# A change to a kernel

A Trainium2 kernel in raw Bass. Each change is traced through the code before it is run; then its result is given, and at the end why.

## The inputs

From the reference program:

~~~python
kernel_name = 'mk_conv_preact_d1_conv_nhwc256_90a124'
_drawn_inputs = setup_inputs
def setup_inputs(seed: int = 0):
    np.random.seed(seed)
    _w = jnp.asarray
    def _rec_inputs():
        import jax
        import jax.numpy as jnp
        _gk = jax.random.key(seed)
        x = -0.0003929 + 0.9999 * jax.random.normal(jax.random.fold_in(_gk, 1), (16, 64, 64, 256), jnp.float32)
        return x
    x = _rec_inputs()
    def _L0_conv_setup():
        import jax, jax.numpy as jnp
        import numpy as np
        B, H, W, C = (16, 64, 64, 256)
        key = jax.random.key(seed)
        k1, k2, k3 = jax.random.split(key, 3)
        x = jax.random.normal(k1, (B, H, W, C), dtype=jnp.float32)
        W_qkv = jax.random.normal(k2, (C, 3 * C), dtype=jnp.float32) / np.sqrt(C)
        W_out = jax.random.normal(k3, (C, C), dtype=jnp.float32) / np.sqrt(C)
        b_out = jnp.zeros((C,), dtype=jnp.float32)
        return {'x': x, 'W_qkv': W_qkv, 'W_out': W_out, 'b_out': b_out}
    _L0_conv_all = _L0_conv_setup()
    _L0_conv_in = {k: v for k, v in _L0_conv_all.items() if k in ('W_qkv', 'W_out', 'b_out', )}
    del _L0_conv_all
    return {
        "x": x,
        "L0_conv_W_qkv": _L0_conv_in["W_qkv"],
        "L0_conv_W_out": _L0_conv_in["W_out"],
        "L0_conv_b_out": _L0_conv_in["b_out"],
    }
def setup_inputs(seed=0):
    import zlib
    import numpy as np
    out = dict(_drawn_inputs(seed))
    spreads = {'L0_conv_b_out': (0.0, 0.1)}
    factors = {}
    for name, (base, spread) in spreads.items():
        noise = np.random.default_rng([zlib.crc32(name.encode()), seed]).standard_normal(out[name].shape)
        drawn = base * np.exp(spread * noise) if base else spread * noise
        out[name] = jnp.asarray(drawn.astype(out[name].dtype))
    for name, factor in factors.items():
        out[name] = (out[name] * factor).astype(out[name].dtype)
    return out
~~~

## The kernel

This version passes the check below. Parts that the changes do not touch are left out, as marked.

~~~python
from contextlib import ExitStack
import concourse.bass as bass
from concourse import mybir
ALU = mybir.AluOpType
ACT = mybir.ActivationFunctionType
AX_X = mybir.AxisListType.X
F32 = mybir.dt.float32
F32R = mybir.dt.float32r
P = 128
GROUPS = 32
EPS = 1e-5
# ... lines 12 to 19 stand in the diff
    CB = C // P
    GC = C // GROUPS
    assert CB == 2 and NCH == 8 and P % GC == 0
    x_chunks = x.rearrange("b h w c -> (b h w) c").rearrange("(g p t) c -> g p (t c)", p=P, t=TILES)
    out_chunks = out.rearrange("b h w c -> (b h w) c").rearrange("(g p t) c -> g p (t c)", p=P, t=TILES)
    with ExitStack() as ctx:
        def sb(name, shape, dt=F32):
            return ctx.enter_context(nc.sbuf_tensor(name, shape, dt))
        def psum(name, shape):
            return ctx.enter_context(nc.psum_tensor(name, shape, F32))
        def sem(name):
            return ctx.enter_context(nc.semaphore(name))
        x_nat = sb("x_nat", [P, NCH, TILES * C])
        xt_hi = sb("xt_hi", [P, NCH + len(DOUBLED), CB, CH], F32R)
        xt_lo = sb("xt_lo", [P, NCH + len(DOUBLED), CB, CH], F32R)
        x_hi = sb("x_hi", [P, 2, TILES * C], F32R)
        x_lo = sb("x_lo", [P, 2, TILES * C], F32R)
# ... lines 37 to 39 left out
        o_stage = sb("o_stage", [P, 2, TILES * C])
# ... lines 41 to 44 left out
        wq_t = sb("wq_t", [P, CB, C])
# ... lines 46 to 48 left out
        b_tile = sb("b_tile", [P, C])
# ... lines 50 to 52 left out
        eye = [zero_eye[:, P:3 * P], zero_eye[:, 0:2 * P]]
        grp = sb("grp", [P, P])
        neg_half = sb("neg_half", [P, CB])
        bn = sb("bn", [P, CB, NCH, 6])
        mv = sb("mv", [P, CB, 2])
        wait_holder = sb("wait_holder", [P, 1])
        dev = sb("dev", [P, CB])
        dev2 = sb("dev2", [P, CB])
        var2 = sb("var2", [P, CB])
        neg_mean = sb("neg_mean", [P, CB])
        var_eps = sb("var_eps", [P, CB])
        rstd = sb("rstd", [P, CB])
        neg_mean_bc = sb("neg_mean_bc", [P, CB, P])
        wk_hi = sb("wk_hi", [P, CB, C], F32R)
        wk_lo = sb("wk_lo", [P, CB, C], F32R)
        wvo_r = sb("wvo_r", [P, CB, C])
        cmax = sb("cmax", [P, NCH, CB])
        neg_max = sb("neg_max", [P, NCH, CB])
        max_step = sb("max_step", [P, NCH, CB])
        alpha = sb("alpha", [P, NCH, CB])
        e_sum = sb("e_sum", [P, NCH, CB])
# ... lines 74 to 79 stand in the diff
        m_hi = sb("m_hi", [P, CB, C], F32R)
        m_lo = sb("m_lo", [P, CB, C], F32R)
        m_diff = u_sb
        wv_t = u_sb
        bias = sb("bias", [P, C])
# ... lines 85 to 91 stand in the diff
        filled = sem("filled")
        consts_ready = sem("consts_ready")
        bn_ready = sem("bn_ready")
        r_read = sem("r_read")
        setup_ps = sem("setup_ps")
        setup_sb = sem("setup_sb")
        xt_ps_ready = sem("xt_ps_ready")
        xt_hi_ready = sem("xt_hi_ready")
        xt_lo_ready = sem("xt_lo_ready")
        mv_ready = sem("mv_ready")
        mean_ps = sem("mean_ps")
        mean_read = sem("mean_read")
        dev2_ready = sem("dev2_ready")
        var2_ready = sem("var2_ready")
        var_ps = sem("var_ps")
# ... lines 107 to 110 left out
        scaled_ready = sem("scaled_ready")
# ... lines 112 to 115 left out
        alpha_ready = sem("alpha_ready")
        e_ready = sem("e_ready")
        et_ready = sem("et_ready")
        e_hi_ready = sem("e_hi_ready")
        e_lo_ready = sem("e_lo_ready")
        x_hi_ready = sem("x_hi_ready")
        x_lo_ready = sem("x_lo_ready")
        a_ready = sem("a_ready")
        a_added = sem("a_added")
# ... lines 125 to 130 stand in the diff
        m_ps = sem("m_ps")
        m_full_ready = sem("m_full_ready")
        m_hi_ready = sem("m_hi_ready")
        m_ready = sem("m_ready")
        m_diff_ready = sem("m_diff_ready")
        bias_ps = sem("bias_ps")
        bias_ready = sem("bias_ready")
        r_ready = sem("r_ready")
        o_ready = sem("o_ready")
        halves = ((0, 0), (0, 1), (1, 0))
        def slot(p, parity):
            return NCH + DOUBLED.index(p) if parity and p in DOUBLED else p
        def image_pairs(engine, period):
            with engine.Fori(0, (B - 2) // 2) as i:
                period(i * 2 + 1, 1)
                period(i * 2 + 2, 0)
# ... lines 147 to 153 stand in the diff
            for p in TURN_ORDER[1:]:
                sp.dma_start(x_nat[:, p, :], x_chunks[p]).then_inc(x_loaded[p], 16)
            def load(b, p):
                sp.wait_ge(x_lo_ready, b * NCH + (p + 1 - NCH))
                sp.dma_start(x_nat[:, p, :], x_chunks[bass.ds(b * NCH + p, 1)].rearrange(
                    "a p n -> (a p) n")).then_inc(x_loaded[p], 16)
            def store(b, p):
                sp.wait_ge(o_ready, b * NCH + (p + 1))
                sp.dma_start(out_chunks[bass.ds(b * NCH + p, 1)].rearrange("a p n -> (a p) n"),
# ... lines 163 to 182 stand in the diff
        @block.gpsimd
        def _(pool):
            nc.gpsimd.memset(ones[:], 1.0).then_inc(consts_ready, 1)
            nc.gpsimd.memset(neg_half[:], -0.5).then_inc(consts_ready, 1)
            nc.gpsimd.memset(zero_eye[:], 0.0).then_inc(filled, 1)
            pool.wait_ge(filled, 1)
            nc.gpsimd.affine_select(out=ident, in_=ident, compare_op=ALU.not_equal, fill=1.0, base=0,
                                    pattern=[[-1, P]], channel_multiplier=1).then_inc(consts_ready, 1)
            nc.gpsimd.memset(grp[:], 1.0 / GC).then_inc(filled, 1)
            pool.wait_ge(filled, 2)
            g3 = grp[:].rearrange("p (g i) -> p g i", i=GC)
# ... lines 194 to 196 left out
            nc.gpsimd.affine_select(out=g3, in_=g3, compare_op=ALU.is_ge, fill=0.0, base=GC - 1,
                                    pattern=[[GC, P // GC], [0, GC]], channel_multiplier=-1).then_inc(consts_ready, 1)
            def rstd_of(b):
                pool.wait_ge(var_eps_ready, b + 1)
                nc.gpsimd.tensor_tensor(rstd[:], var_eps[:], neg_half[:], ALU.pow).then_inc(rstd_ready, 1)
            def add_bias(b, p):
                pool.wait_ge(r_read, b * NCH + (p + 1))
                if p == 0:
                    pool.wait_ge(bias_ready, b + 1)
# ... lines 206 to 249 stand in the diff
                    for ws, xs in halves:
                        if j == 0 and d == 0 and ws == 1:
                            pe.wait_ge(wk_ready, b + 1)
                        for c in range(CB):
                            last = nc.tensor.matmul(ps_k[:, j % 2, d, :],
                                                    (wk_hi, wk_lo)[ws][:, c, d * P:(d + 1) * P],
                                                    (xt_hi, xt_lo)[xs][:, slot(j, parity), c, :],
                                                    start=(n == 0), stop=(n == 3 * CB - 1))
                            n += 1
                last.then_inc(k_ready, 1)
            def turn_e(b, j, h):
                for u in range(2):
                    t = 2 * h + u
                    for d in range(CB):
                        last = nc.tensor.transpose(ps_t[:, h, u * C + d * P:u * C + (d + 1) * P],
                                                   e_dn[:, j % 2, d, t * P:(t + 1) * P], ident)
                last.then_inc(et_ready, 1)
            def gather(b, j, h):
                pe.wait_ge(e_lo_ready, b * (2 * NCH) + (2 * j + h + 1))
# ... lines 269 to 275 stand in the diff
                        for n, (es, xs) in enumerate(halves):
                            first = h == 0 and u == 0 and d == 0 and n == 0
                            final = h == 1 and u == 1 and n == 2
                            last = nc.tensor.matmul(ps_a[:, j % 2, d * C:(d + 1) * C],
                                                    (e_hi, e_lo)[es][:, h, u * C + d * P:u * C + (d + 1) * P],
                                                    (x_hi, x_lo)[xs][:, j % 2, t * C:(t + 1) * C],
                                                    start=first, stop=final, skip_group_check=True)
                if h == 1:
                    last.then_inc(a_ready, 1)
            def attend(b, parity, first):
                pe.wait_ge(wk_hi_ready, b + 1)
                pe.wait_ge(xt_lo_ready, b * NCH + NCH)
# ... lines 288 to 338 stand in the diff
                            pe.wait_ge(m_ready, b + 1)
                        for c in range(CB):
                            last = nc.tensor.matmul(ps_k[:, p % 2, t // 2, (t % 2) * C:(t % 2 + 1) * C],
                                                    (xt_hi, xt_lo)[xs][:, slot(p, parity), c, t * P:(t + 1) * P],
                                                    (m_hi, m_lo)[ms][:, c, :],
# ... lines 344 to 350 stand in the diff
                for n in range(CB):
                    for c in range(CB):
                        last = nc.tensor.transpose(
                            ps_k[:, i, n, c * P:(c + 1) * P],
# ... lines 355 to 361 stand in the diff
                    last = nc.tensor.matmul(ps_k[:, 0, c, 0:C], wv_t[:, e, c * P:(c + 1) * P], wo[:, e, :],
                                            start=(e == 0), stop=(e == CB - 1))
            last.then_inc(setup_ps, 1)
# ... lines 365 to 405 stand in the diff
            emit(B - 1, 1, 7)
        @block.scalar
# ... lines 408 to 414 stand in the diff
                nc.scalar.activation(e_hi[:, h, :], ps_t[:, h, :], ACT.Copy).then_inc(e_hi_ready, 1)
            def x_high(b, j):
                if j >= 2:
                    act.wait_ge(a_ready, b * NCH + (j - 1))
                nc.scalar.activation(x_hi[:, j % 2, :], x_nat[:, j, :], ACT.Copy).then_inc(x_hi_ready, 1)
            def exps(b, j):
                act.wait_ge(shift_ready, b * NCH + (j + 1))
                for d in range(CB):
                    last = nc.scalar.activation(e_dn[:, j % 2, d, :], ps_k[:, j % 2, d, :], ACT.Exp,
                                                bias=neg_max[:, j, d:d + 1], accum_out=e_sum[:, j, d:d + 1])
                last.then_inc(e_ready, 1)
# ... lines 426 to 432 stand in the diff
                    if j >= 1:
                        e_high(b, j - 1, 0)
# ... lines 435 to 440 stand in the diff
                act.wait_ge(r_ready, b * NCH + (p + 1))
                if not (first and p < 2):
                    act.wait_ge(stored[p % 2], b * (16 * NCH // 2) + 16 * (p // 2))
                nc.scalar.activation(o_stage[:, p % 2, :], ps_k[:, p % 2, :, :].rearrange("p g n -> p (g n)"),
                                     ACT.Copy).then_inc(r_read, 1)
            def period(b, parity, first=False, last=False):
# ... lines 447 to 488 stand in the diff
                turn_low(b, parity, n)
            def stats(b, parity):
                turn_stats(b, NCH - 1)
                dve.wait_ge(bn_ready, b + 1)
                nc.vector.memset(wait_holder[:], 0.0)
                for c in range(CB):
# ... lines 495 to 508 stand in the diff
                for c in range(CB):
                    last = nc.vector.tensor_scalar(wk_hi[:, c, :], wk[:, c, :], rstd[:, c:c + 1], None, ALU.mult)
                last.then_inc(wk_hi_ready, 1)
                dve.wait_ge(wk_hi_ready, b + 1)
                for c in range(CB):
                    last = nc.vector.scalar_tensor_tensor(out=wk_lo[:, c, :], in0=wk[:, c, :],
                                                          scalar=rstd[:, c:c + 1], in1=wk_hi[:, c, :].bitcast(F32),
                                                          op0=ALU.mult, op1=ALU.subtract)
                last.then_inc(wk_ready, 1)
                for c in range(CB):
                    nc.vector.tensor_scalar(wvo_r[:, c, :], wvo[:, c, :], rstd[:, c:c + 1], None, ALU.mult)
                    last = nc.vector.tensor_scalar(neg_mean_bc[:, c, :], ones[:], neg_mean[:, c:c + 1], None,
                                                   ALU.mult)
                last.then_inc(scaled_ready, 1)
            def chunk_max(b, j):
                dve.wait_ge(k_ready, b * NCH + (j + 1))
                nc.vector.tensor_reduce(cmax[:, j, :], ps_k[:, j % 2, :, :], AX_X, ALU.max).then_inc(cmax_ready, 1)
            def shift(b, j):
                dve.wait_ge(cmax_ready, b * NCH + (j + 1))
                if j == 0:
                    nc.vector.tensor_scalar(neg_max[:, 0, :], cmax[:, 0, :], -1.0, None,
                                            ALU.mult).then_inc(shift_ready, 1)
                    return
                nc.vector.scalar_tensor_tensor(out=neg_max[:, j, :], in0=cmax[:, j, :], scalar=-1.0,
                                               in1=neg_max[:, j - 1, :], op0=ALU.mult,
                                               op1=ALU.min).then_inc(shift_ready, 1)
                dve.wait_ge(shift_ready, b * NCH + (j + 1))
                nc.vector.tensor_tensor(max_step[:, j, :], neg_max[:, j, :], neg_max[:, j - 1, :],
                                        ALU.subtract).then_inc(step_ready, 1)
            def e_low(b, j, h):
# ... lines 539 to 563 stand in the diff
                                        ALU.subtract).then_inc(x_lo_ready, 1)
            def attend(b):
                for j in range(NCH):
                    chunk_max(b, j)
                    if j >= 1:
                        e_low(b, j - 1, 0)
                    shift(b, j)
                    if j >= 1:
                        e_low(b, j - 1, 1)
# ... lines 573 to 601 stand in the diff
                dve.wait_ge(m_full_ready, b + 1)
# ... lines 603 to 616 stand in the diff
            nc.vector.tensor_copy(wk[:], wqkv[:, :, C:2 * C]).then_inc(setup_sb, 1)
            dve.wait_ge(setup_ps, 3)
            nc.vector.tensor_copy(wvo[:], ps_k[:, 0, :, 0:C]).then_inc(setup_sb, 1)
            dve.wait_ge(setup_ps, 4)
            nc.vector.tensor_copy(wq_sum[:], ps_k[:, 1, 0, 0:C]).then_inc(setup_sb, 1)
            nc.vector.tensor_copy(b_tile[:], ps_k[:, 1, 1, 0:C]).then_inc(setup_sb, 1)
            dve.wait_ge(setup_sb, 6)
            for n in range(NCH - 1):
                turn(0, 0, n)
# ... lines 626 to 641 stand in the diff
            image_pairs(dve, period)
            period(B - 1, 1, last=True)
_INS = ["x", "L0_conv_W_qkv", "L0_conv_W_out", "L0_conv_b_out"]
def kernel(**inputs):
    import numpy as np
    import concourse.bacc as bacc
    from concourse.bass_utils import run_bass_kernel_spmd
    nc = bacc.Bacc("TRN2", target_bir_lowering=False, num_devices=1)
    arrays, args = {}, []
# ... lines 651 to 658 left out
~~~

## The check

Each version is built for the chip and then run in the instruction-level simulator with its race detector on. The run must end, and the outputs must be finite and agree with the reference within bounds. A version can fail by a data race, a semaphore race, a deadlock, NaN or inf, wrong values, a read of memory that it has not written, or a refusal by the build. The simulator fills memory that was never written with NaN and refuses most reads of bytes that still belong to an earlier tile. The race detector takes semaphore waits and drains, with what follows from them, as order. Queue order serves between TensorE's matmuls and transposes, except in the row-tile case below; on another engine it does not order a compute instruction's write after an earlier compute instruction's read, whatever the distance. It also counts as data races, when nothing orders them, two engines on one PSUM bank and 32-partition quadrant, reads included; two matmuls from different row tiles of one tiling mode into one bank and quadrant; and two Pool instructions in which different Q7 cores both read or both write the same 16 partitions, the cores being counted from each operand's start partition. A wait on an engine's compute instruction covers its earlier compute instructions. Most reads of SBUF or PSUM bytes last written under another tensor's name are refused, padding included.

## Change 1, to the kernel above

~~~diff
--- before.py
+++ after.py
@@ -12,8 +12,8 @@
 TILES = 4
 CH = TILES * P
 LATE = (6, 7)
-TURN_ORDER = (0, 4, 1, 5, 2, 3, 6, 7)
-DOUBLED = (0, 4, 5, 6, 7)
+TURN_ORDER = (4, 5, 6, 0, 7, 1, 2, 3)
+DOUBLED = (3, 4, 5, 6, 7)
 def build(nc: bass.Bass, x: bass.AP, w_qkv: bass.AP, w_out: bass.AP, b_out: bass.AP, out: bass.AP):
     B, H, W, C = x.shape
     NCH = H * W // CH
@@ -74,6 +74,7 @@
         z = sb("z", [P, CB])
         z_old = sb("z_old", [P, NCH, CB])
         rz = sb("rz", [P, CB])
+        alpha_rz = sb("alpha_rz", [P, CB])
         acc = sb("acc", [P, CB, C])
         u_sb = sb("u_sb", [P, CB, C])
         m_full = acc
@@ -85,7 +86,7 @@
         ps_k = psum("ps_k", [P, 2, CB, CH])
         ps_t = psum("ps_t", [P, 2, 2 * C])
         ps_a = psum("ps_a", [P, 2, CB * C])
-        ps_turn = (ps_t, ps_a)
+        ps_turn = [(ps_t, ps_a)[n in (2, 4, 6)] for n in range(NCH)]
         w_loaded = sem("w_loaded")
         x_loaded = [sem(f"x_loaded{p}") for p in range(NCH)]
         stored = [sem(f"stored{i}") for i in range(2)]
@@ -125,6 +126,8 @@
         z_old_ready = sem("z_old_ready")
         z_ready = sem("z_ready")
         rz_ready = sem("rz_ready")
+        alpha_rz_ready = sem("alpha_rz_ready")
+        a_scaled = sem("a_scaled")
         a_norm = sem("a_norm")
         u_ps = sem("u_ps")
         u_ready = sem("u_ready")
@@ -147,7 +150,8 @@
         block = ctx.enter_context(nc.Block())
         @block.sync
         def _(sp):
-            sp.dma_start(x_nat[:, 0, :], x_chunks[0]).then_inc(x_loaded[0], 16)
+            p0 = TURN_ORDER[0]
+            sp.dma_start(x_nat[:, p0, :], x_chunks[p0]).then_inc(x_loaded[p0], 16)
             sp.dma_start(wqkv, w_qkv.rearrange("(j p) n -> p j n", p=P)).then_inc(w_loaded, 16)
             sp.dma_start(wo, w_out.rearrange("(j p) n -> p j n", p=P)).then_inc(w_loaded, 16)
             sp.dma_start(b_row[:], b_out.rearrange("(a n) -> a n", a=1)).then_inc(w_loaded, 16)
@@ -163,20 +167,20 @@
                              o_stage[:, p % 2, :]).then_inc(stored[p % 2], 16)
             def period(b, parity, first=False, last=False):
                 if not first:
-                    store(b - 1, 4)
-                    store(b - 1, 5)
+                    for p in (3, 4, 5):
+                        store(b - 1, p)
                 if not last:
                     for p in range(NCH):
                         load(b + 1, p)
                 if not first:
                     for p in LATE:
                         store(b - 1, p)
-                for p in range(4):
+                for p in range(3):
                     store(b, p)
             period(0, 0, first=True)
             image_pairs(sp, period)
             period(B - 1, 1, last=True)
-            for p in range(4, NCH):
+            for p in range(3, NCH):
                 store(B - 1, p)
             for s in stored:
                 sp.wait_ge(s, 16 * B * NCH // 2)
@@ -206,44 +210,51 @@
                 o = o_stage[:, p % 2, :].rearrange("p (t c) -> p t c", t=TILES)
                 nc.gpsimd.tensor_tensor(o, o, bias[:].unsqueeze(1).broadcast_to([P, TILES, C]),
                                         ALU.add).then_inc(o_ready, 1)
+            def take_diff(b):
+                pool.wait_ge(m_full_ready, b + 1)
+                for i in range(CB):
+                    last = nc.gpsimd.tensor_tensor(m_diff[:, i, :], m_full[:, i, :], eye[i], ALU.subtract)
+                last.then_inc(m_diff_ready, 1)
             def period(b, parity, first=False, last=False):
                 if not first:
-                    for p in LATE:
+                    for p in (5, *LATE):
                         add_bias(b - 1, p)
-                for p in range(4):
+                take_diff(b)
+                for p in range(3):
                     add_bias(b, p)
                 if not last:
                     rstd_of(b + 1)
+                add_bias(b, 3)
                 add_bias(b, 4)
-                add_bias(b, 5)
             rstd_of(0)
             period(0, 0, first=True)
             image_pairs(pool, period)
             period(B - 1, 1, last=True)
-            for p in LATE:
+            for p in (5, *LATE):
                 add_bias(B - 1, p)
         @block.tensor
         def _(pe):
             def turn(b, parity, n, first=False):
                 p = TURN_ORDER[n]
-                to = ps_turn[n % 2]
+                to = ps_turn[n]
                 pe.wait_ge(x_loaded[p], b * 16 + 16)
-                if n >= 2:
+                if n == 1:
+                    pe.wait_ge(xt_lo_ready, b * NCH + 1)
+                elif n >= 3:
                     pe.wait_ge(xt_lo_ready, b * NCH + (n - 1))
-                elif n == 1 and not first:
-                    pe.wait_ge(bias_ready, b)
-                elif n == 0 and not first:
-                    pe.wait_ge(e_lo_ready, b * (2 * NCH))
+                elif n == 2 and not first:
+                    pe.wait_ge(m_full_ready, b)
                 for c in range(CB):
                     for t in range(TILES):
                         last = nc.tensor.transpose(to[:, c, t * P:(t + 1) * P],
                                                    x_nat[:, p, t * C + c * P:t * C + (c + 1) * P], ident)
                 last.then_inc(xt_ps_ready, 1)
-            def stats(b):
+            def stats_mean(b):
                 pe.wait_ge(mv_ready, b + 1)
-                nc.tensor.matmul(ps_t[:, 0, 0:CB], grp[:], mv[:, :, 0], start=True, stop=True).then_inc(mean_ps, 1)
+                nc.tensor.matmul(ps_a[:, 0, 0:CB], grp[:], mv[:, :, 0], start=True, stop=True).then_inc(mean_ps, 1)
+            def stats_var(b):
                 pe.wait_ge(var2_ready, b + 1)
-                nc.tensor.matmul(ps_t[:, 0, CB:2 * CB], grp[:], var2[:], start=True, stop=True).then_inc(var_ps, 1)
+                nc.tensor.matmul(ps_a[:, 1, 0:CB], grp[:], var2[:], start=True, stop=True).then_inc(var_ps, 1)
             def keys(b, parity, j):
                 for d in range(CB):
                     n = 0
@@ -269,7 +280,7 @@
                 if h == 0:
                     pe.wait_ge(x_lo_ready, b * NCH + (j + 1))
                     if j >= 2:
-                        pe.wait_ge(a_added, b * NCH + (j - 1))
+                        pe.wait_ge(a_added, b * (NCH - 1) + (j - 1))
                 for u in range(2):
                     t = 2 * h + u
                     for d in range(CB):
@@ -288,51 +299,56 @@
                 if not first:
                     pe.wait_ge(r_read, b * NCH - 3)
                 keys(b, parity, 0)
-                for j in range(NCH):
-                    if j + 1 < NCH:
-                        if j >= 1:
-                            pe.wait_ge(e_ready, b * NCH + j)
-                        elif not first:
-                            pe.wait_ge(r_read, b * NCH - 2)
-                        keys(b, parity, j + 1)
+                if not first:
+                    emit(b - 1, 1 - parity, 5)
+                pe.wait_ge(e_ready, b * NCH + 1)
+                turn_e(b, 0, 0)
+                turn_e(b, 0, 1)
+                if not first:
+                    pe.wait_ge(r_read, b * NCH - 2)
+                keys(b, parity, 1)
+                gather(b, 0, 0)
+                for j in range(1, NCH - 1):
+                    pe.wait_ge(e_ready, b * NCH + j)
+                    keys(b, parity, j + 1)
                     pe.wait_ge(e_ready, b * NCH + (j + 1))
-                    if j >= 1:
-                        pe.wait_ge(e_lo_ready, b * (2 * NCH) + (2 * j - 1))
+                    pe.wait_ge(e_lo_ready, b * (2 * NCH) + (2 * j - 1))
                     turn_e(b, j, 0)
-                    if j >= 1:
-                        gather(b, j - 1, 1)
+                    gather(b, j - 1, 1)
                     turn_e(b, j, 1)
                     gather(b, j, 0)
-                gather(b, NCH - 1, 1)
             def combine_u(b):
-                pe.wait_ge(a_norm, b + 1)
                 for c in range(CB):
                     for d in range(CB):
-                        last = nc.tensor.matmul(ps_a[:, 0, c * C:(c + 1) * C], acc[:, d, c * P:(c + 1) * P],
-                                                wq_t[:, d, :], start=(c == 0 and d == 0), stop=(d == CB - 1),
-                                                skip_group_check=True)
-                last.then_inc(u_ps, 1)
+                        if c == 0:
+                            pe.wait_ge(a_norm, b * CB + (d + 1))
+                        last = nc.tensor.matmul(ps_a[:, c, 0:C], acc[:, d, c * P:(c + 1) * P],
+                                                wq_t[:, d, :], start=(d == 0), stop=(d == CB - 1))
+                    last.then_inc(u_ps, 1)
             def combine_m(b):
+                pe.wait_ge(scaled_ready, b + 1)
                 pe.wait_ge(u_ready, b + 1)
-                pe.wait_ge(scaled_ready, b + 1)
                 for i in range(CB):
                     for c in range(CB):
-                        last = nc.tensor.matmul(ps_a[:, 1, i * C:(i + 1) * C], u_sb[:, c, i * P:(i + 1) * P],
-                                                wvo_r[:, c, :], start=(i == 0 and c == 0), stop=(c == CB - 1),
-                                                skip_group_check=True)
-                last.then_inc(m_ps, 1)
-            def bias_row(b):
+                        last = nc.tensor.matmul(ps_a[:, i, 0:C], u_sb[:, c, i * P:(i + 1) * P],
+                                                wvo_r[:, c, :], start=(c == 0), stop=(c == CB - 1))
+                    last.then_inc(m_ps, 1)
+            def bias_row(b, first):
                 pe.wait_ge(m_diff_ready, b + 1)
-                for c in range(CB):
-                    last = nc.tensor.matmul(ps_a[:, 0, 0:C], neg_mean_bc[:, c, :], m_diff[:, c, :],
+                if not first:
+                    pe.wait_ge(r_read, b * NCH)
+                for c in range(CB):
+                    last = nc.tensor.matmul(ps_k[:, 1, 0, 0:C], neg_mean_bc[:, c, :], m_diff[:, c, :],
                                             start=(c == 0), stop=(c == CB - 1))
                 last.then_inc(bias_ps, 1)
-            def emit(b, parity, p, first=False):
-                if p not in LATE and not (first and p < 2):
+            def emit(b, parity, p, parts=(0, 1), first=False):
+                if p not in (1, *LATE) and not (first and p == 0) and 0 in parts:
                     pe.wait_ge(r_read, b * NCH + (p - 1))
                 if p == 0:
                     pe.wait_ge(m_hi_ready, b + 1)
-                for t in range(TILES):
+                if p == 1 and 0 in parts:
+                    pe.wait_ge(bias_ready, b + 1)
+                for t in range(2 * parts[0], 2 * parts[-1] + 2):
                     n = 0
                     for ms, xs in halves:
                         if p == 0 and t == 0 and ms == 1:
@@ -344,7 +360,8 @@
                                                     start=(t % 2 == 0 and n == 0), stop=(n == 3 * CB - 1),
                                                     skip_group_check=True)
                             n += 1
-                last.then_inc(r_ready, 1)
+                if 1 in parts:
+                    last.then_inc(r_ready, 1)
             pe.wait_ge(consts_ready, 4)
             pe.wait_ge(w_loaded, 48)
             for i, first_col in enumerate((0, 2 * C)):
@@ -355,7 +372,6 @@
                             wqkv[:, c, first_col + n * P:first_col + (n + 1) * P], ident)
                 last.then_inc(setup_ps, 1)
             turn(0, 0, 0, first=True)
-            turn(0, 0, 1, first=True)
             pe.wait_ge(setup_sb, 2)
             for c in range(CB):
                 for e in range(CB):
@@ -365,41 +381,55 @@
             for d in range(CB):
                 nc.tensor.matmul(ps_k[:, 1, 0, 0:C], ones[:], wq_t[:, d, :], start=(d == 0), stop=(d == CB - 1))
             nc.tensor.matmul(ps_k[:, 1, 1, 0:C], ones[0:1, :], b_row[:], start=True, stop=True).then_inc(setup_ps, 1)
-            for n in range(2, NCH):
+            for n in range(1, NCH):
                 turn(0, 0, n, first=True)
-            stats(0)
+            stats_mean(0)
+            stats_var(0)
             pe.wait_ge(setup_sb, 6)
             def period(b, parity, first=False, last=False):
                 def next_turn(n):
                     if not last:
                         turn(b + 1, 1 - parity, n)
+                def late(p, part):
+                    if not first:
+                        emit(b - 1, 1 - parity, p, (part,))
                 attend(b, parity, first)
+                gather(b, NCH - 2, 1)
+                late(6, 0)
+                pe.wait_ge(e_ready, b * NCH + NCH)
+                turn_e(b, NCH - 1, 0)
+                turn_e(b, NCH - 1, 1)
+                late(6, 1)
+                gather(b, NCH - 1, 0)
+                gather(b, NCH - 1, 1)
                 next_turn(0)
-                if not first:
-                    emit(b - 1, 1 - parity, 6)
+                late(7, 0)
                 combine_u(b)
-                if not first:
-                    emit(b - 1, 1 - parity, 7)
+                late(7, 1)
                 combine_m(b)
-                emit(b, parity, 0, first)
-                bias_row(b)
                 next_turn(1)
-                emit(b, parity, 1, first)
                 next_turn(2)
+                emit(b, parity, 0, first=first)
+                bias_row(b, first)
                 next_turn(3)
+                emit(b, parity, 1, (0,))
+                next_turn(4)
+                emit(b, parity, 1, (1,))
+                next_turn(5)
                 emit(b, parity, 2)
-                next_turn(4)
-                emit(b, parity, 3)
-                next_turn(5)
                 next_turn(6)
                 next_turn(7)
-                emit(b, parity, 4)
-                emit(b, parity, 5)
+                emit(b, parity, 3)
                 if not last:
-                    stats(b + 1)
+                    stats_mean(b + 1)
+                emit(b, parity, 4, (0,))
+                if not last:
+                    stats_var(b + 1)
+                emit(b, parity, 4, (1,))
             period(0, 0, first=True)
             image_pairs(pe, period)
             period(B - 1, 1, last=True)
+            emit(B - 1, 1, 5)
             pe.wait_ge(r_read, B * NCH - 3)
             emit(B - 1, 1, 6)
             pe.wait_ge(r_read, B * NCH - 2)
@@ -408,7 +438,7 @@
         def _(act):
             def turn(b, parity, n):
                 act.wait_ge(xt_ps_ready, b * NCH + (n + 1))
-                nc.scalar.activation(xt_hi[:, slot(TURN_ORDER[n], parity), :, :], ps_turn[n % 2][:],
+                nc.scalar.activation(xt_hi[:, slot(TURN_ORDER[n], parity), :, :], ps_turn[n][:],
                                      ACT.Copy).then_inc(xt_hi_ready, 1)
             def e_high(b, j, h):
                 act.wait_ge(et_ready, b * (2 * NCH) + (2 * j + h + 1))
@@ -426,7 +456,7 @@
                 if j >= 1:
                     act.wait_ge(step_ready, b * (NCH - 1) + j)
                     nc.scalar.activation(alpha[:, j, :], max_step[:, j, :], ACT.Exp).then_inc(alpha_ready, 1)
-            def attend(b):
+            def attend(b, first):
                 for p in range(NCH):
                     act.wait_ge(x_loaded[p], b * 16 + 16)
                 for j in range(NCH):
@@ -435,6 +465,8 @@
                         e_high(b, j - 1, 1)
                     x_high(b, j)
                     exps(b, j)
+                    if j == 0 and not first:
+                        emit(b - 1, 5)
                 e_high(b, NCH - 1, 0)
                 e_high(b, NCH - 1, 1)
             def emit(b, p, first=False):
@@ -447,42 +479,42 @@
                 def next_turn(n):
                     if not last:
                         turn(b + 1, 1 - parity, n)
-                attend(b)
+                attend(b, first)
+                if not first:
+                    emit(b - 1, 6)
                 next_turn(0)
                 if not first:
-                    for p in LATE:
-                        emit(b - 1, p)
+                    emit(b - 1, 7)
+                next_turn(1)
+                next_turn(2)
                 emit(b, 0, first)
-                next_turn(1)
+                next_turn(3)
+                next_turn(4)
                 emit(b, 1, first)
-                next_turn(2)
-                next_turn(3)
+                next_turn(5)
                 emit(b, 2)
-                next_turn(4)
-                emit(b, 3)
-                next_turn(5)
                 next_turn(6)
                 next_turn(7)
+                emit(b, 3)
                 emit(b, 4)
-                emit(b, 5)
             for n in range(NCH):
                 turn(0, 0, n)
             period(0, 0, first=True)
             image_pairs(act, period)
             period(B - 1, 1, last=True)
-            for p in LATE:
+            for p in (5, *LATE):
                 emit(B - 1, p)
         @block.vector
         def _(dve):
             def turn_stats(b, n):
                 dve.wait_ge(xt_hi_ready, b * NCH + (n + 1))
                 for c in range(CB):
-                    last = nc.vector.bn_stats(bn[:, c, n, :], ps_turn[n % 2][:, c, :])
+                    last = nc.vector.bn_stats(bn[:, c, n, :], ps_turn[n][:, c, :])
                 if n == NCH - 1:
                     last.then_inc(bn_ready, 1)
             def turn_low(b, parity, n):
                 s = slot(TURN_ORDER[n], parity)
-                nc.vector.tensor_tensor(xt_lo[:, s, :, :], ps_turn[n % 2][:], xt_hi[:, s, :, :].bitcast(F32),
+                nc.vector.tensor_tensor(xt_lo[:, s, :, :], ps_turn[n][:], xt_hi[:, s, :, :].bitcast(F32),
                                         ALU.subtract).then_inc(xt_lo_ready, 1)
             def turn(b, parity, n):
                 turn_stats(b, n)
@@ -495,14 +527,14 @@
                     last = nc.vector.bn_aggr(mv[:, c, :], bn[:, c, :, :].rearrange("p k s -> p (k s)"))
                 last.then_inc(mv_ready, 1)
                 dve.wait_ge(mean_ps, b + 1)
-                nc.vector.tensor_tensor(dev[:], mv[:, :, 0], ps_t[:, 0, 0:CB], ALU.subtract)
-                nc.vector.tensor_scalar(neg_mean[:], ps_t[:, 0, 0:CB], -1.0, None, ALU.mult).then_inc(mean_read, 1)
+                nc.vector.tensor_tensor(dev[:], mv[:, :, 0], ps_a[:, 0, 0:CB], ALU.subtract)
+                nc.vector.tensor_scalar(neg_mean[:], ps_a[:, 0, 0:CB], -1.0, None, ALU.mult).then_inc(mean_read, 1)
                 dve.wait_ge(mean_read, b + 1)
                 nc.vector.tensor_tensor(dev2[:], dev[:], dev[:], ALU.mult).then_inc(dev2_ready, 1)
                 dve.wait_ge(dev2_ready, b + 1)
                 nc.vector.tensor_tensor(var2[:], dev2[:], mv[:, :, 1], ALU.add).then_inc(var2_ready, 1)
                 dve.wait_ge(var_ps, b + 1)
-                nc.vector.tensor_scalar(var_eps[:], ps_t[:, 0, CB:2 * CB], EPS, None,
+                nc.vector.tensor_scalar(var_eps[:], ps_a[:, 1, 0:CB], EPS, None,
                                         ALU.add).then_inc(var_eps_ready, 1)
                 turn_low(b, parity, NCH - 1)
                 dve.wait_ge(rstd_ready, b + 1)
@@ -539,25 +571,49 @@
                 dve.wait_ge(e_hi_ready, b * (2 * NCH) + (2 * j + h + 1))
                 nc.vector.tensor_tensor(e_lo[:, h, :], ps_t[:, h, :], e_hi[:, h, :].bitcast(F32),
                                         ALU.subtract).then_inc(e_lo_ready, 1)
+            def add_z(b, j):
+                if j == 0:
+                    dve.wait_ge(e_ready, b * NCH + 1)
+                    nc.vector.tensor_copy(z[:], e_sum[:, 0, :]).then_inc(z_ready, 1)
+                    return
+                dve.wait_ge(alpha_ready, b * (NCH - 1) + j)
+                dve.wait_ge(z_ready, b * NCH + j)
+                nc.vector.tensor_tensor(z_old[:, j, :], z[:], alpha[:, j, :], ALU.mult).then_inc(z_old_ready, 1)
+                dve.wait_ge(z_old_ready, b * (NCH - 1) + j)
+                nc.vector.tensor_tensor(z[:], z_old[:, j, :], e_sum[:, j, :], ALU.add).then_inc(z_ready, 1)
             def add_a(b, j):
+                add_z(b, j)
                 dve.wait_ge(a_ready, b * NCH + (j + 1))
                 if j == 0:
-                    nc.vector.tensor_copy(z[:], e_sum[:, 0, :]).then_inc(z_ready, 1)
                     nc.vector.tensor_copy(acc[:], ps_a[:, 0, :].rearrange("p (d c) -> p d c", d=CB)).then_inc(
                         a_added, 1)
                     return
-                dve.wait_ge(alpha_ready, b * (NCH - 1) + j)
-                dve.wait_ge(a_added, b * NCH + j)
-                dve.wait_ge(z_ready, b * NCH + j)
-                nc.vector.tensor_tensor(z_old[:, j, :], z[:], alpha[:, j, :], ALU.mult).then_inc(z_old_ready, 1)
+                dve.wait_ge(a_added, b * (NCH - 1) + j)
                 for d in range(CB):
                     last = nc.vector.scalar_tensor_tensor(out=acc[:, d, :], in0=acc[:, d, :],
                                                           scalar=alpha[:, j, d:d + 1],
                                                           in1=ps_a[:, j % 2, d * C:(d + 1) * C],
                                                           op0=ALU.mult, op1=ALU.add)
                 last.then_inc(a_added, 1)
-                dve.wait_ge(z_old_ready, b * (NCH - 1) + j)
-                nc.vector.tensor_tensor(z[:], z_old[:, j, :], e_sum[:, j, :], ALU.add).then_inc(z_ready, 1)
+            def scale_a(b):
+                add_z(b, NCH - 1)
+                dve.wait_ge(z_ready, b * NCH + NCH)
+                nc.vector.reciprocal(rz[:], z[:]).then_inc(rz_ready, 1)
+                dve.wait_ge(rz_ready, b + 1)
+                nc.vector.tensor_tensor(alpha_rz[:], alpha[:, NCH - 1, :], rz[:],
+                                        ALU.mult).then_inc(alpha_rz_ready, 1)
+                dve.wait_ge(alpha_rz_ready, b + 1)
+                dve.wait_ge(a_added, b * (NCH - 1) + (NCH - 1))
+                for d in range(CB):
+                    last = nc.vector.tensor_scalar(acc[:, d, :], acc[:, d, :], alpha_rz[:, d:d + 1], None, ALU.mult)
+                last.then_inc(a_scaled, 1)
+            def finish_a(b):
+                dve.wait_ge(a_scaled, b + 1)
+                dve.wait_ge(a_ready, b * NCH + NCH)
+                for d in range(CB):
+                    nc.vector.scalar_tensor_tensor(out=acc[:, d, :], in0=ps_a[:, (NCH - 1) % 2, d * C:(d + 1) * C],
+                                                   scalar=rz[:, d:d + 1], in1=acc[:, d, :],
+                                                   op0=ALU.mult, op1=ALU.add).then_inc(a_norm, 1)
             def x_low(b, j):
                 dve.wait_ge(x_hi_ready, b * NCH + (j + 1))
                 nc.vector.tensor_tensor(x_lo[:, j % 2, :], x_nat[:, j, :], x_hi[:, j % 2, :].bitcast(F32),
@@ -573,29 +629,23 @@
                     if j >= 2:
                         add_a(b, j - 2)
                     x_low(b, j)
+                add_a(b, NCH - 2)
                 e_low(b, NCH - 1, 0)
                 e_low(b, NCH - 1, 1)
-                add_a(b, NCH - 2)
-                add_a(b, NCH - 1)
-            def normalise(b):
-                dve.wait_ge(z_ready, b * NCH + NCH)
-                nc.vector.reciprocal(rz[:], z[:]).then_inc(rz_ready, 1)
-                dve.wait_ge(rz_ready, b + 1)
-                for d in range(CB):
-                    last = nc.vector.tensor_scalar(acc[:, d, :], acc[:, d, :], rz[:, d:d + 1], None, ALU.mult)
-                last.then_inc(a_norm, 1)
+                scale_a(b)
+                finish_a(b)
             def take_u(b):
-                dve.wait_ge(u_ps, b + 1)
-                for c in range(CB):
+                for c in range(CB):
+                    dve.wait_ge(u_ps, b * CB + (c + 1))
                     last = nc.vector.scalar_tensor_tensor(out=u_sb[:, c, :], in0=wq_sum[:],
                                                           scalar=neg_mean[:, c:c + 1],
-                                                          in1=ps_a[:, 0, c * C:(c + 1) * C],
+                                                          in1=ps_a[:, c, 0:C],
                                                           op0=ALU.mult, op1=ALU.add)
                 last.then_inc(u_ready, 1)
             def take_m(b):
-                dve.wait_ge(m_ps, b + 1)
                 for i in range(CB):
-                    last = nc.vector.scalar_tensor_tensor(out=m_full[:, i, :], in0=ps_a[:, 1, i * C:(i + 1) * C],
+                    dve.wait_ge(m_ps, b * CB + (i + 1))
+                    last = nc.vector.scalar_tensor_tensor(out=m_full[:, i, :], in0=ps_a[:, i, 0:C],
                                                           scalar=rstd[:, i:i + 1], in1=eye[i],
                                                           op0=ALU.mult, op1=ALU.add)
                 last.then_inc(m_full_ready, 1)
@@ -603,14 +653,11 @@
                 nc.vector.tensor_copy(m_hi[:], m_full[:]).then_inc(m_hi_ready, 1)
                 dve.wait_ge(m_hi_ready, b + 1)
                 nc.vector.tensor_tensor(m_lo[:], m_full[:], m_hi[:].bitcast(F32), ALU.subtract).then_inc(m_ready, 1)
-                for i in range(CB):
-                    last = nc.vector.tensor_tensor(m_diff[:, i, :], m_full[:, i, :], eye[i], ALU.subtract)
-                last.then_inc(m_diff_ready, 1)
             def bias_row(b, first):
                 dve.wait_ge(bias_ps, b + 1)
                 if not first:
                     dve.wait_ge(o_ready, b * NCH)
-                nc.vector.tensor_tensor(bias[:], ps_a[:, 0, 0:C], b_tile[:], ALU.add).then_inc(bias_ready, 1)
+                nc.vector.tensor_tensor(bias[:], ps_k[:, 1, 0, 0:C], b_tile[:], ALU.add).then_inc(bias_ready, 1)
             for i, to in enumerate((wq_t, wv_t)):
                 dve.wait_ge(setup_ps, i + 1)
                 nc.vector.tensor_copy(to[:], ps_k[:, i, :, 0:C]).then_inc(setup_sb, 1)
@@ -626,16 +673,18 @@
             stats(0, 0)
             def period(b, parity, first=False, last=False):
                 attend(b)
-                normalise(b)
                 if not last:
                     turn_stats(b + 1, 0)
                 take_u(b)
                 if not last:
                     turn_low(b + 1, 1 - parity, 0)
                 take_m(b)
+                if not last:
+                    turn(b + 1, 1 - parity, 1)
+                    turn(b + 1, 1 - parity, 2)
                 bias_row(b, first)
                 if not last:
-                    for n in range(1, NCH - 1):
+                    for n in range(3, NCH - 1):
                         turn(b + 1, 1 - parity, n)
                     stats(b + 1, 1 - parity)
             period(0, 0, first=True)
~~~

### Trace

1. The diff in order.
- Constants: TURN_ORDER is (4,5,6,0,7,1,2,3); DOUBLED is (3..7), still five entries.
- New `alpha_rz` [P,2] and semaphores `alpha_rz_ready`, `a_scaled`.
- `ps_turn` is `ps_a` for n = 2, 4, 6, otherwise `ps_t`.
- SP: loads p0 = 4 first; stores 3, 4, 5 move to the next period, and the tail stores 3..7.
- Pool: `take_diff` arrives; add_bias 5 moves to the next period.
- PE: new turn waits, stats in `ps_a`, attend unrolled, a_added counted by 7, combine_u/m one bank per row, the bias row in `ps_k[:,1,0]`, emit split in parts.
- ACT: reordered to match. DVE: add_z, scale_a, finish_a; m_diff removed; turns 1 and 2 before bias_row.

2. Banks of the turns. `ps_k` has four banks, `ps_t` two, `ps_a` two. Turn 0 of b+1 overwrites `ps_t` without a wait of its own. Is e_low(7) still reading? `gather(b, NCH - 1, 1)` precedes it and waits e_lo_ready 16b+16, so no. Turn 1 waits xt_lo_ready 8(b+1)+1, the release of turn 0. Turn 2 waits m_full_ready b+1, after take_m's reads of both `ps_a` banks. Turns 3, 4, 5, 6, 7 wait for +2, +3, +4, +5, +6, which release turns 1, 2, 3, 4, 5, the earlier users of the same tensor. The ACT reads are inside these counts, since turn_low waits xt_hi_ready.

3. Stats. `ps_a[:, 0, 0:CB]` follows turn 6; mv_ready comes after turn_low(6) on DVE, and a wait covers earlier instructions. The variance uses bank 1, and var2_ready is later still. Both results are read before wk_hi_ready, for which attend waits before gather(0,0) writes. No collision.

4. Slots of xt. Turn 0..2 of b+1 overwrite p = 4, 5, 6 in the other parity; their last readers are emits 4, 5, 6 of b-1, all earlier on PE (emit 5 in attend, emit 6 before turn 0). Turn 3 is p=0, undoubled, after emit(b,0). Turn 4 is p=7, after late(7,1). Turn 5 is p=1, after both parts of emit 1. Turn 6 is p=2, after emit 2. Turn 7 is p=3, now doubled, with emit(b,3) following it on the other slot. ACT writes only after xt_ps_ready, which covers those matmuls.

5. `ps_k`. keys(0) waits r_read 8b-3, so emit 4 is read. emit(b-1,5) waits r_read 8(b-1)+4, so emit 3 is read. keys(1) waits 8b-2, so emit 5 is read. late(6) writes `ps_k[0]` after e_ready 8b+7 (loop j=6), so chunk 6 is consumed; late(7) writes `ps_k[1]` after e_ready 8b+8. emit(b,0) waits r_read 8b-1. The bias row goes to `ps_k[1,0]` after r_read 8b. Emit 1 has lost its own r_read wait; is that safe? `pe.wait_ge(bias_ready, b + 1)` follows the bias row's r_read wait, and part 1 is behind it on PE. In image 0 the e_ready 8 wait serves. Emits 2, 3, 4 wait +1, +2, +3. Each bank starts with t even, n = 0, so the split leaves the accumulation flags right.

6. Attend by hand. j=0: keys 0, emit 5, e_ready 8b+1, turn_e(0,0) and (0,1), keys 1, gather(0,0). ACT goes exps 0, emit 5, then e_high(0,*); DVE goes shift 0, x_low 0, chunk_max 1, which waits for keys 1. keys 1 needs only emit 5 read, whose o_stage slot needs store(b-1,3); that is SP's first instruction of the period, and Pool's add_bias(b-1,3) is in the previous period. No cycle. j=2: x_high(2) needs a_ready 8b+1 from gather(0,1), issued in j=1; gather(2,0) needs a_added 7b+1 from add_a(0), and x_lo_ready 8b+3 from x_low(2), both in DVE's j=2. End: gather(6,1) waits e_lo 16b+14, which also frees both halves of `ps_t` for turn_e(7). gather(7,0) waits a_added 7b+6, which is add_a(5), the last reader of `ps_a[1]`.

7. Softmax sums. z_ready rises 8 per image, z_old_ready and a_added 7. add_z(j) for j>=1 waits alpha_ready 7b+j; ACT issues alpha after exps(j), so e_sum[j] is covered. scale_a waits z_ready 8b+8, rz_ready, alpha_rz_ready, a_added 7b+7; finish_a waits a_scaled and a_ready 8b+8. The result is acc·alpha7/z + A7/z, the old formula. alpha_rz is written before its read, and its rewrite next image follows the a_scaled wait.

8. combine_u writes `ps_a[0]` at a_norm 2b+1 while finish_a d=1 may read `ps_a[1]`: different banks, and add_a(6)'s read of bank 0 is earlier on DVE. c=1 comes after a_norm 2b+2. take_u reads bank c at u_ps 2b+c+1 while PE fills the other. combine_m begins after u_ready; take_m waits m_ps 2b+i+1. Each bank opens its own group with `start`.

9. `m_diff` is `u_sb`, `m_full` is `acc`. Does Pool's read of acc race with add_a(0) of the next image? DVE bias_row waits bias_ps, which follows m_diff_ready on PE. DVE's own m_lo read of acc is ordered too: m_ready is waited for in emit(b,0), before bias_row on PE. Pool's write of u_sb follows m_full_ready, hence m_ps, hence PE's last reads. The operands are all SBUF and start at partition 0, so each Q7 core keeps to its own 16 partitions; the Trainium skill's GPSIMD page bars Pool only from PSUM.

10. Tail order for deadlock. PE: turn 0, late 7a, u, late 7b, m, turns 1, 2, emit 0, bias, turn 3, emit 1a, turn 4, emit 1b, turn 5, emit 2, turns 6, 7, emit 3, mean, emit 4a, var, emit 4b. ACT consumes emit 6, turn 0, emit 7, turns 1, 2, emit 0, turns 3, 4, emit 1, turn 5, emit 2, turns 6, 7, emits 3, 4: the same completion order. DVE runs take_u, turn_low 0, take_m, turns 1, 2, bias_row, turns 3 on; each producer is earlier. Pool's add_bias 5, 6, 7 precede take_diff and need only ACT emits up to 7. rstd_of(b+1) follows add_bias 2, and ACT emit 4 needs only store(b,2). SP's loads need x_lo of attend b alone.

11. Ends. Image 15: emits 5, 6, 7 wait r_read +4, +5, +6; ACT, Pool and SP handle 5, 6, 7 likewise, SP with 3..7 in order. Setup: turn 1 waits for turn_low 0, which waits for setup_sb 6; the PE setup matmuls precede turn 1. The wait of n=2 is skipped, with `ps_a` untouched. finish_a has one PSUM operand. The SBUF growth is one tiny tensor.

12. No fault found. The riskiest new access is the bias row in `ps_k[:,1,0]` between emits 7 and 1, closed by `pe.wait_ge(r_read, b * NCH)` and the bias_ready wait. The forecast is a pass.

Verdict before the run: it passes the check (chance of passing: 88 in 100).

### Result

The version passed the check.

## Why change 1 passed

A near version failed with a data race:

~~~text
PsumBankConflict: PSUM bank conflict (core 0): Activation READ(ps_t) and the earlier PE WRITE(ps_t) both use PSUM bank 4, partitions 0-31, and nothing orders them: the earlier instruction is PE instruction #35 and engine Activation is only synchronized with PE instructions through #31.
Prior Instruction I-600 :  PE Matmult out=[dt.float32@ps_t_set+384:[[1024, 128], [1, 128]]] in=[dt.float32@zero_eye_set+128:[[384, 128], [1, 128]], dt.float32@x_nat_set+6912:[[8192, 128], [1, 128]]] start_tensor_calc=True stop_tensor_calc=True is_transpose=True tile_size=(128, 128) tile_position=(0, 0) 
[cut]
~~~

From that version to this one:

~~~diff
--- before.py
+++ after.py
@@ -237,5 +237,5 @@
             def turn(b, parity, n, first=False):
                 p = TURN_ORDER[n]
-                to = ps_turn[n % 2]
+                to = ps_turn[n]
                 pe.wait_ge(x_loaded[p], b * 16 + 16)
                 if n == 1:
@@ -439,5 +439,5 @@
             def turn(b, parity, n):
                 act.wait_ge(xt_ps_ready, b * NCH + (n + 1))
-                nc.scalar.activation(xt_hi[:, slot(TURN_ORDER[n], parity), :, :], ps_turn[n % 2][:],
+                nc.scalar.activation(xt_hi[:, slot(TURN_ORDER[n], parity), :, :], ps_turn[n][:],
                                      ACT.Copy).then_inc(xt_hi_ready, 1)
             def e_high(b, j, h):
@@ -510,10 +510,10 @@
                 dve.wait_ge(xt_hi_ready, b * NCH + (n + 1))
                 for c in range(CB):
-                    last = nc.vector.bn_stats(bn[:, c, n, :], ps_turn[n % 2][:, c, :])
+                    last = nc.vector.bn_stats(bn[:, c, n, :], ps_turn[n][:, c, :])
                 if n == NCH - 1:
                     last.then_inc(bn_ready, 1)
             def turn_low(b, parity, n):
                 s = slot(TURN_ORDER[n], parity)
-                nc.vector.tensor_tensor(xt_lo[:, s, :, :], ps_turn[n % 2][:], xt_hi[:, s, :, :].bitcast(F32),
+                nc.vector.tensor_tensor(xt_lo[:, s, :, :], ps_turn[n][:], xt_hi[:, s, :, :].bitcast(F32),
                                         ALU.subtract).then_inc(xt_lo_ready, 1)
             def turn(b, parity, n):
~~~

The riskiest place is turn 2 of image 0. The new waits give n == 1 a wait on `xt_lo_ready`, n >= 3 a wait, and n == 2 only `elif n == 2 and not first:`. So the first turn 2 follows turn 1 on PE with no wait for turn 1's readers. That is sound only because `ps_turn[n]` puts turn 2 in `ps_a`, unused so far, while turn 1 sits in `ps_t`.

The near version kept `ps_turn[n % 2]` on the eight-entry list, whose entries 0 and 1 are both `ps_t`. Every turn then went to `ps_t`. The message agrees: `x_nat_set+6912` is 6·1024 + 768, so p = 6, which is `TURN_ORDER[2]`, at t = 3, c = 0; `ps_t_set+384` is the same t and c. Activation was synchronized through PE #31, likely turn 1's last transpose, and #35 is then turn 2's fourth. The pair is likely ACT's copy of turn 1 against that write.

In the kernel before the change `n % 2` indexed a two-entry tuple, so banks alternated, and `if n >= 2:` waited for `xt_lo_ready`.

The deciding rule, that two engines may not share a PSUM bank and 32-partition quadrant unordered, comes from the message; the PSUM skill page states the same hazard for the chip (not run).

The trace in hindsight. The forecast was right. Steps 1 and 2 decided it: they placed turns 0 and 1 in `ps_t` and turn 2 in `ps_a`, and matched each wait to the earlier user of the same tensor; step 11 closed the missing wait with "`ps_a` untouched". Two details are false, and neither changes the verdict. Step 1 says that stores 3, 4 and 5 move to the next period, but `store(b - 1, 4)` and `store(b - 1, 5)` stood there already, so only store 3 moves. Step 2 says that `turn_low` waits for `xt_hi_ready`, but that wait is in `turn_stats`, which comes earlier on DVE for the same turn, so the order holds. Recounted: turns 3 to 7 wait for +2 to +6; `late(6)` follows `e_ready` 8b+7; `gather(6,1)` waits for 16b+14; `a_added` rises 7 per image. Step 12 names the bias row as the riskiest access; the near run shows the turn buffers as another. Step 9's "all SBUF" leans on the left-out declaration behind `eye`, and the pass agrees with it. The pass settles the order doubts of steps 6 and 10 for the simulator only.

To carry over. When a buffer list changes length and a wait is dropped because a step now has a different PSUM tensor, check that every engine's index into that list (writer and readers) really picks that tensor, above all on the first pass, where no wait stands in.
